# A change to a kernel

A Trainium2 kernel in Tile for eight cores. Each change is traced through the code before it is run; then its result is given, and at the end why.

## The inputs

From the reference program:

~~~python
kernel_name = 'mk_seq_preln_d1_jaxref_r8_5134b7'
~~~

The reference program's inputs, by name, type and shape, before any split over the cores:

~~~text
L0_attn_x: bfloat16 [4, 1024, 128]
L0_attn_time_decay: bfloat16 [128]
L0_attn_time_mix_k: bfloat16 [1, 1, 128]
L0_attn_time_mix_v: bfloat16 [1, 1, 128]
L0_attn_time_mix_r: bfloat16 [1, 1, 128]
L0_attn_Wk: bfloat16 [128, 128]
L0_attn_Wv: bfloat16 [128, 128]
L0_attn_Wr: bfloat16 [128, 128]
L0_attn_Wo: bfloat16 [128, 128]
L0_attn_ln_g: bfloat16 [128]
L0_attn_ln_b: bfloat16 [128]
L0_ffn_ew: bfloat16 [6, 3]
L0_ffn_act_w: bfloat16 [6]
L0_ffn_We: bfloat16 [20, 128, 128]
L0_ffn_be: bfloat16 [20, 128]
L0_ffn_Wq: bfloat16 [6, 128, 128]
L0_ffn_Wk: bfloat16 [6, 128, 128]
L0_ffn_Wv: bfloat16 [6, 128, 128]
L0_ffn_Wo: bfloat16 [6, 128, 128]
L0_ffn_ln_g: bfloat16 [128]
L0_ffn_ln_b: bfloat16 [128]
~~~

## The kernel

This version passes the check below.

~~~python
import concourse.bass as bass
import concourse.tile as tile
from concourse import mybir
from concourse.masks import make_identity
FP = mybir.dt.float32
BF = mybir.dt.bfloat16
ACT = mybir.ActivationFunctionType
ALU = mybir.AluOpType
AX = mybir.AxisListType
NN = 6
GROUPS = [list(range(8))]
def input_shard_spec():
    return {"L0_attn_x": (("core_a", "core_b"), None, None)}
def edges():
    out, lind = [], 0
    for c in range(NN):
        n = min(c + 1, 5)
        s = c - n
        out.append((lind + n - 1, lind, lind + n // 2, c - 1, s, s + n // 2))
        lind += n
    return out
def kernel(tc, ins, outs):
    nc = tc.nc
    out = outs[0]
    V, S, G, T = nc.vector, nc.scalar, nc.gpsimd, nc.tensor
    E = edges()
    pid = nc.partition_id()
    half = pid % 2
    peer = nc.s_assert_within(pid + 1 - half - half, 0, 7)
    from contextlib import ExitStack
    with ExitStack() as st:
        cp = st.enter_context(tc.tile_pool(name="const", bufs=1))
        fr = ExitStack()
        fp = fr.enter_context(tc.tile_pool(name="front", bufs=1))
        xt = cp.tile([128, 8, 128], BF, name="xt")
        nc.sync.dma_start(out=xt[:], in_=ins["L0_attn_x"][0].rearrange("(t p) f -> p t f", p=128))
        w4 = fp.tile([128, 4, 128], BF, name="w4")
        for i, n in enumerate(("Wk", "Wv", "Wr", "Wo")):
            nc.scalar.dma_start(out=w4[:, i, :], in_=ins["L0_attn_" + n][:, :])
        vec = fp.tile([32, 128], BF, name="vec")
        V.memset(vec[:], 0.0)
        for i, n in enumerate(("time_mix_k", "time_mix_v", "time_mix_r")):
            nc.sync.dma_start(out=vec[i : i + 1, :], in_=ins["L0_attn_" + n][0])
        for i, n in enumerate(("time_decay", "ln_g", "ln_b")):
            nc.sync.dma_start(out=vec[3 + i : 4 + i, :], in_=ins["L0_attn_" + n][None, :])
        nc.sync.dma_start(out=vec[6:26, :], in_=ins["L0_ffn_be"][:, :])
        We = fp.tile([128, 20, 128], BF, name="We")
        nc.sync.dma_start(out=We[:], in_=ins["L0_ffn_We"].rearrange("e i o -> i e o"))
        Wq = fp.tile([128, NN, 128], BF, name="Wq")
        Wk = fp.tile([128, NN, 128], BF, name="Wk")
        Wv = fp.tile([128, NN, 128], BF, name="Wv")
        Wo = fp.tile([128, NN, 128], BF, name="Wo")
        for t_, n in ((Wq, "Wq"), (Wk, "Wk"), (Wv, "Wv"), (Wo, "Wo")):
            nc.gpsimd.dma_start(out=t_[:], in_=ins["L0_ffn_" + n].rearrange("c i o -> i c o"))
        ew_b = fp.tile([128, 18], BF, name="ew_b")
        nc.gpsimd.dma_start(out=ew_b[:], in_=ins["L0_ffn_ew"].rearrange("c k -> (c k)").partition_broadcast(128))
        aw_b = fp.tile([128, 6], BF, name="aw_b")
        nc.gpsimd.dma_start(out=aw_b[:], in_=ins["L0_ffn_act_w"][:].partition_broadcast(128))
        gln = cp.tile([128, 128], BF, name="gln")
        nc.gpsimd.dma_start(out=gln[:], in_=ins["L0_ffn_ln_g"][:].partition_broadcast(128))
        bln = cp.tile([128, 128], BF, name="bln")
        nc.gpsimd.dma_start(out=bln[:], in_=ins["L0_ffn_ln_b"][:].partition_broadcast(128))
        idb = cp.tile([128, 128], BF, name="idb")
        make_identity(nc, idb[:])
        ones1 = cp.tile([1, 128], BF, name="ones1")
        V.memset(ones1[:], 1.0)
        kone = cp.tile([128, 1], FP, name="kone")
        V.memset(kone[:], 0.0)
        for j in range(4):
            V.memset(kone[32 * j : 32 * j + 1, :], 1.0)
        ew = cp.tile([128, 6, 3], FP, name="ew")
        V.tensor_copy(ew[:].rearrange("p c k -> p (c k)"), ew_b[:])
        ewq = cp.tile([128, 6], FP, name="ewq")
        V.tensor_scalar(ewq[:], ew[:, :, 0], 0.25, None, op0=ALU.mult)
        aw = cp.tile([128, 6], FP, name="aw")
        V.tensor_copy(aw[:], aw_b[:])
        hT = cp.tile([128, 1024], BF, name="hT")
        x1 = cp.tile([128, 8, 128], FP, name="x1")
        x1o = cp.tile([128, 4, 128], FP, name="x1o")
        Cq = cp.tile([128, NN, 2, 128], BF, name="Cq")
        Ck = cp.tile([128, NN, 2, 128], BF, name="Ck")
        Cv = cp.tile([128, NN, 128], BF, name="Cv")
        WoS = cp.tile([128, NN, 128], BF, name="WoS")
        WeS = cp.tile([128, NN, 128], BF, name="WeS")
        qb = cp.tile([128, NN, 2], FP, name="qb")
        nb = cp.tile([128, NN], FP, name="nb")
        nbrow = cp.tile([1, 128], BF, name="nbrow")
        kaug = [[cp.tile([128, 1024], BF, name=f"ka{c}_{g}") for g in range(2)] for c in range(NN)]
        vaug = [cp.tile([128, 8, 8, 17], BF, name=f"va{c}") for c in range(NN)]
        for c in range(NN):
            G.memset(vaug[c][:], 1.0)
        mw = [[[cp.tile([128, 128], BF, name=f"mw{a}{g}{t}") for t in range(2)] for g in range(2)] for a in range(2)]
        for a in range(2):
            for g in range(2):
                for t in range(2):
                    G.memset(mw[a][g][t][:], 0.0)
        with tc.tile_pool(name="fps", bufs=4, space=bass.MemoryType.PSUM) as pp, tc.tile_pool(
            name="fps1", bufs=2, space=bass.MemoryType.PSUM
        ) as pp1:
            cols_p = pp1.tile([128, 32], BF, name="cols_p", tag="t")
            T.transpose(cols_p[:], vec[:, :], idb[0:32, 0:32])
            cols = fp.tile([128, 32], FP, name="cols")
            V.tensor_copy(cols[:], cols_p[:])
            colsb = fp.tile([128, 32], BF, name="colsb")
            V.tensor_copy(colsb[:], cols_p[:])
            tmc = fp.tile([128, 3], FP, name="tmc")
            V.tensor_scalar(tmc[:], cols[:, 0:3], -1.0, 1.0, op0=ALU.mult, op1=ALU.add)
            td = fp.tile([128, 1], FP, name="td")
            S.activation(td[:], cols[:, 3:4], ACT.Exp)
            wT_p = pp1.tile([128, 4, 128], BF, name="wT_p", tag="t")
            for i in range(4):
                T.transpose(wT_p[:, i, :], w4[:, i, :], idb[:])
            wm = fp.tile([128, 3, 2, 128], BF, name="wm")
            woT = fp.tile([128, 128], BF, name="woT")
            for i in range(3):
                V.tensor_scalar(wm[:, i, 0, :], wT_p[:, i, :], cols[:, i : i + 1], None, op0=ALU.mult)
                V.tensor_scalar(wm[:, i, 1, :], wT_p[:, i, :], tmc[:, i : i + 1], None, op0=ALU.mult)
            V.tensor_copy(woT[:], wT_p[:, 3, :])
            def ln_stats(src, mv, rstd, tiles, a, b):
                stt = fp.tile([128, 8, 6], FP, name="bnst", bufs=2)
                for t in tiles:
                    V.bn_stats(stt[:, t, :], src[:, t, :])
                for t in tiles:
                    V.bn_aggr(mv[:, t, :], stt[:, t, :])
                lo, hi = tiles[0], tiles[-1] + 1
                V.tensor_scalar(rstd[:, lo:hi], mv[:, lo:hi, 1], a, b, op0=ALU.mult, op1=ALU.add)
                S.activation(rstd[:, lo:hi], rstd[:, lo:hi], ACT.Ln)
                S.activation(rstd[:, lo:hi], rstd[:, lo:hi], ACT.Exp, scale=-0.5)
            mv1 = fp.tile([128, 8, 2], FP, name="mv1")
            rs1 = fp.tile([128, 8], FP, name="rs1")
            zT = fp.tile([128, 1025], BF, name="zT")
            V.memset(zT[:, 0:1], 0.0)
            z = fp.tile([128, 8, 128], BF, name="z")
            ek = fp.tile([128, 1024], FP, name="ek")
            kv = fp.tile([128, 1024], FP, name="kv")
            er = fp.tile([128, 1024], FP, name="er")
            den = fp.tile([128, 1024], FP, name="den")
            num = fp.tile([128, 1024], FP, name="num")
            gg = fp.tile([128, 1024], BF, name="gg")
            h = fp.tile([128, 8, 128], BF, name="h")
            mv2 = fp.tile([128, 8, 2], FP, name="mv2")
            rs2 = fp.tile([128, 8], FP, name="rs2")
            eps1 = 1e-5
            for hf in range(2):
                tiles = list(range(4 * hf, 4 * hf + 4))
                ln_stats(xt, mv1, rs1, tiles, 1.0 + eps1, eps1 * eps1)
                for t in tiles:
                    V.tensor_scalar(
                        z[:, t, :], xt[:, t, :], mv1[:, t, 0:1], rs1[:, t : t + 1], op0=ALU.subtract, op1=ALU.mult
                    )
                zp = pp1.tile([128, 4, 128], BF, name="zp", tag="t")
                for i, t in enumerate(tiles):
                    T.transpose(zp[:, i, :], z[:, t, :], idb[:])
                sl = slice(512 * hf, 512 * hf + 512)
                V.tensor_scalar(
                    zT[:, 1 + 512 * hf : 513 + 512 * hf],
                    zp[:].rearrange("p t f -> p (t f)"),
                    cols[:, 4:5],
                    cols[:, 5:6],
                    op0=ALU.mult,
                    op1=ALU.add,
                )
                ps = []
                for i in range(3):
                    p_ = pp.tile([128, 512], FP, name="pkvr", tag="m")
                    T.matmul(p_[:], wm[:, i, 0, :], zT[:, 1 + 512 * hf : 513 + 512 * hf], start=True, stop=False)
                    T.matmul(p_[:], wm[:, i, 1, :], zT[:, 512 * hf : 512 + 512 * hf], start=False, stop=True)
                    ps.append(p_)
                S.activation(ek[:, sl], ps[0][:], ACT.Exp)
                S.activation(er[:, sl], ps[2][:], ACT.Exp, scale=-1.0)
                V.tensor_tensor(out=kv[:, sl], in0=ps[1][:], in1=ek[:, sl], op=ALU.mult)
                tdb = td[:, 0:1].to_broadcast([128, 512])
                for dst, src in ((den, ek), (num, kv)):
                    init = 0.0 if hf == 0 else dst[:, 511:512]
                    V.tensor_tensor_scan(dst[:, sl], tdb, src[:, sl], init, op0=ALU.mult, op1=ALU.add)
                G.tensor_scalar(er[:, sl], er[:, sl], 1.0, 1.0, op0=ALU.mult, op1=ALU.add)
                dd = fp.tile([128, 512], FP, name="dd", bufs=2)
                V.scalar_tensor_tensor(dd[:], den[:, sl], 1e-8, er[:, sl], op0=ALU.add, op1=ALU.mult)
                V.reciprocal(dd[:], dd[:])
                V.tensor_tensor(out=gg[:, sl], in0=num[:, sl], in1=dd[:], op=ALU.mult)
                yp = pp.tile([128, 4, 128], FP, name="yp", tag="m")
                for i, t in enumerate(tiles):
                    T.matmul(yp[:, i, :], gg[:, 128 * t : 128 * t + 128], woT[:], start=True, stop=True)
                V.tensor_tensor(
                    out=x1[:, tiles[0] : tiles[-1] + 1, :], in0=yp[:], in1=xt[:, tiles[0] : tiles[-1] + 1, :], op=ALU.add
                )
                ln_stats(x1, mv2, rs2, tiles, 1.0, 1e-5)
                for t in tiles:
                    V.tensor_scalar(
                        h[:, t, :], x1[:, t, :], mv2[:, t, 0:1], rs2[:, t : t + 1], op0=ALU.subtract, op1=ALU.mult
                    )
                hp = pp1.tile([128, 4, 128], BF, name="hp", tag="t")
                for i, t in enumerate(tiles):
                    T.transpose(hp[:, i, :], h[:, t, :], idb[:])
                off = half * 512 if hf == 0 else 512 - half * 512
                V.tensor_copy(hT[:, bass.ds(off, 512)], hp[:].rearrange("p t f -> p (t f)"))
            G.tensor_copy(x1o[:], x1[:, bass.ds(half * 4, 4), :])
            Wqa = fp.tile([128, NN, 2, 4, 32], BF, name="Wqa")
            Wka = fp.tile([128, NN, 2, 4, 32], BF, name="Wka")
            for a_, w_ in ((Wqa, Wq), (Wka, Wk)):
                G.memset(a_[:], 0.0)
                G.tensor_copy(
                    a_[:].rearrange("p c g j e -> p (c g j) e")[:, :, 1:17],
                    w_[:].rearrange("p c (gj d) -> p (c gj) d", d=16),
                )
            used = sorted({e for r in E for e in r[:3]})
            WeT = fp.tile([128, 20, 128], BF, name="WeT")
            for i0 in range(0, len(used), 4):
                us = used[i0 : i0 + 4]
                wp = pp1.tile([128, 4, 128], BF, name="wp", tag="t")
                for i, e in enumerate(us):
                    T.transpose(wp[:, i, :], We[:, e, :], idb[:])
                for i, e in enumerate(us):
                    S.copy(WeT[:, e, :], wp[:, i, :])
            bias_p = pp1.tile([128, 32], FP, name="bias_p", tag="t")
            for c in range(NN):
                eq, ek_, ev = E[c][:3]
                cq_p = pp.tile([128, 512], FP, name="cq_p", tag="m")
                T.matmul(cq_p[:, 0:256], WeT[:, eq, :], Wqa[:, c].rearrange("p g j e -> p (g j e)"), start=True, stop=True)
                T.matmul(cq_p[:, 256:512], WeT[:, ek_, :], Wka[:, c].rearrange("p g j e -> p (g j e)"), start=True, stop=True)
                cv_p = pp.tile([128, 512], FP, name="cv_p", tag="m")
                T.matmul(cv_p[:, 0:128], WeT[:, ev, :], Wv[:, c, :], start=True, stop=True)
                S.mul(Cq[:, c].rearrange("p g e -> p (g e)"), cq_p[:, 0:256], ewq[:, c : c + 1])
                S.mul(Ck[:, c].rearrange("p g e -> p (g e)"), cq_p[:, 256:512], ew[:, c, 1:2])
                S.mul(Cv[:, c, :], cv_p[:, 0:128], ew[:, c, 2:3])
                for g in range(2):
                    T.matmul(
                        bias_p[:, 2 * c + g : 2 * c + g + 1],
                        Wqa[:, c, g].rearrange("p j e -> p (j e)"),
                        colsb[:, 6 + eq : 7 + eq],
                        start=True,
                        stop=True,
                    )
                T.matmul(bias_p[:, 12 + c : 13 + c], Wv[:, c, :], colsb[:, 6 + ev : 7 + ev], start=True, stop=True)
                G.tensor_scalar(WoS[:, c, :], Wo[:, c, :], aw[:, c : c + 1], 1.0, op0=ALU.mult, op1=ALU.mult)
                G.tensor_scalar(WeS[:, c, :], We[:, eq, :], ew[:, c, 0:1], 1.0, op0=ALU.mult, op1=ALU.mult)
            for g in range(2):
                V.tensor_tensor(
                    out=qb[:, :, g], in0=bias_p[:, 0:12].rearrange("p (c g) -> p c g", g=2)[:, :, g], in1=ewq[:], op=ALU.mult
                )
            bv = fp.tile([128, NN], BF, name="bv")
            V.tensor_tensor(out=bv[:], in0=bias_p[:, 12:18], in1=ew[:, :, 2], op=ALU.mult)
            bo_p = pp1.tile([128, 8], FP, name="bo_p", tag="t")
            for c in range(NN):
                T.matmul(bo_p[:, c : c + 1], WoS[:, c, :], bv[:, c : c + 1], start=True, stop=True)
            for c in range(NN):
                eq = E[c][0]
                V.tensor_scalar(
                    nb[:, c : c + 1], cols[:, 6 + eq : 7 + eq], ew[:, c, 0:1], bo_p[:, c : c + 1], op0=ALU.mult, op1=ALU.add
                )
            nb5 = fp.tile([128, 1], BF, name="nb5")
            V.tensor_copy(nb5[:], nb[:, 5:6])
            br_p = pp1.tile([1, 128], FP, name="br_p", tag="t")
            T.matmul(br_p[:], nb5[:], idb[:], start=True, stop=True)
            V.tensor_copy(nbrow[:], br_p[:])
        fr.close()
        wk = st.enter_context(tc.tile_pool(name="work", bufs=2, reuse_waits="tile"))
        natp = st.enter_context(tc.tile_pool(name="natp", bufs=2, space=bass.MemoryType.PSUM, reuse_waits="tile"))
        stp = st.enter_context(tc.tile_pool(name="stp", bufs=2, space=bass.MemoryType.PSUM, reuse_waits="tile"))
        cxp = st.enter_context(tc.tile_pool(name="cxp", bufs=1, space=bass.MemoryType.PSUM, reuse_waits="tile"))
        msp = st.enter_context(tc.tile_pool(name="msp", bufs=1, space=bass.MemoryType.PSUM, reuse_waits="tile"))
        own = {(-1, a): hT[:, 256 * a : 256 * a + 256] for a in range(2)}
        oth = {(-1, a): hT[:, 512 + 256 * a : 768 + 256 * a] for a in range(2)}
        for c in range(NN - 1):
            for a in range(2):
                own[c, a] = cp.tile([128, 256], BF, name=f"own{c}{a}")[:]
                if c < 3:
                    oth[c, a] = cp.tile([128, 256], BF, name=f"oth{c}{a}")[:]
        def src(n, q):
            return own[n, q] if q < 2 else oth[n, q - 2]
        def make_k(c, g, b):
            n = E[c][4]
            p_ = msp.tile([128, 512], FP, name="kp", tag="m")
            if n == -1:
                T.matmul(p_[:], Ck[:, c, g, :], hT[:, 512 * b : 512 * b + 512], start=True, stop=True)
            else:
                for i in range(2):
                    T.matmul(p_[:, 256 * i : 256 * i + 256], Ck[:, c, g, :], src(n, 2 * b + i), start=True, stop=True)
            S.add(kaug[c][g][:, 512 * b : 512 * b + 512], p_[:], kone[:, 0:1])
        def make_v(c, qs):
            n = E[c][5]
            p_ = msp.tile([128, len(qs), 2, 128], FP, name="vp", tag="m")
            for x, q in enumerate(qs):
                for i in range(2):
                    T.matmul(p_[:, x, i, :], src(n, q)[:, 128 * i : 128 * i + 128], Cv[:, c, :], start=True, stop=True)
            S.copy(
                vaug[c][:, 2 * qs[0] : 2 * qs[0] + 2 * len(qs), :, 0:16],
                p_[:].rearrange("p x t (h d) -> p (x t) h d", d=16),
            )
        qa, qm, cx, pts, cns, cts = {}, {}, {}, {}, {}, {}
        def make_q(c, a):
            qa[c, a] = wk.tile([128, 2, 256], BF, name="qa", bufs=4)
            qp = msp.tile([128, 2, 256], FP, name="qp", tag="m")
            for g in range(2):
                T.matmul(qp[:, g, :], Cq[:, c, g, :], own[c - 1, a], start=True, stop=True)
            for g in range(2):
                S.add(qa[c, a][:, g, :], qp[:, g, :], qb[:, c, g : g + 1])
        def make_qm(c, a, g):
            q2 = msp.tile([128, 256], FP, name="q2", tag="m")
            T.matmul(q2[:], Cq[:, c, g, :], own[c - 1, a], start=True, stop=False)
            for t in range(2):
                T.matmul(q2[:, 128 * t : 128 * t + 128], mw[a][g][t][:], idb[:], start=False, stop=(t == 1))
            qm[c, a, g] = wk.tile([128, 256], BF, name="qm", bufs=3)
            S.add(qm[c, a, g][:], q2[:], qb[:, c, g : g + 1])
        def nat_parts(c, a, g, u):
            j, t = u // 2, u % 2
            rows = slice(32 * j, 32 * j + 17)
            ns = natp.tile([128, 1024], FP, name="ns")
            def mm(b):
                T.matmul(
                    ns[:, 512 * b : 512 * b + 512],
                    qa[c, a][rows, g, 128 * t : 128 * t + 128],
                    kaug[c][g][rows, 512 * b : 512 * b + 512],
                    start=True,
                    stop=True,
                )
            def red():
                V.tensor_reduce(mw[a][g][t][:, 32 * j : 32 * j + 1], ns[:], axis=AX.X, op=ALU.max, negate=True)
            return [lambda: mm(0), lambda: mm(1)], red
        def exp_parts(c, a, g, ue):
            j = ue // 2
            rows = slice(32 * j, 32 * j + 17)
            if ue % 2 == 0:
                pts[c, a, 4 * g + j] = wk.tile([128, 8, 256], BF, name="pt", bufs=16)
            pt = pts[c, a, 4 * g + j]
            mms, exps = [], []
            for x in range(2):
                k2 = 2 * (ue % 2) + x
                sp = stp.tile([128, 2, 256], FP, name="sp")
                for i in range(2):
                    kt = 2 * k2 + i
                    def mm(sp=sp, i=i, kt=kt):
                        T.matmul(
                            sp[:, i, :],
                            kaug[c][g][rows, 128 * kt : 128 * kt + 128],
                            qm[c, a, g][rows, :],
                            start=True,
                            stop=True,
                        )
                    mms.append(mm)
                exps.append(lambda sp=sp, k2=k2: S.activation(pt[:, 2 * k2 : 2 * k2 + 2, :], sp[:], ACT.Exp))
            return mms, exps
        def ctx(c, a, hd):
            if hd == 0:
                cx[c, a] = cxp.tile([128, 2, 8, 17], FP, name="cx")
            pt = pts.pop((c, a, hd))
            for t in range(2):
                for kt in range(8):
                    T.matmul(
                        cx[c, a][:, t, hd, :],
                        pt[:, kt, 128 * t : 128 * t + 128],
                        vaug[c][:, kt, hd, :],
                        start=(kt == 0),
                        stop=(kt == 7),
                    )
        def post0(c, a):
            x_ = cx[c, a]
            rc = wk.tile([128, 2, 8], FP, name="rc")
            V.reciprocal(rc[:], x_[:, :, :, 16])
            cn = cns[c, a] = wk.tile([128, 2, 128], BF, name="cn")
            for t in range(2):
                V.tensor_tensor(
                    out=cn[:, t, :].rearrange("p (h d) -> p h d", d=16),
                    in0=x_[:, t, :, 0:16],
                    in1=rc[:, t, :].unsqueeze(2).to_broadcast([128, 8, 16]),
                    op=ALU.mult,
                )
        def post1(c, a):
            ctp = msp.tile([128, 2, 128], BF, name="ctp", tag="m")
            for t in range(2):
                T.transpose(ctp[:, t, :], cns[c, a][:, t, :], idb[:])
            cts[c, a] = wk.tile([128, 256], BF, name="ct")
            S.copy(cts[c, a][:], ctp[:].rearrange("p t q -> p (t q)"))
        def post2(c, a):
            ct = cts[c, a]
            if c < NN - 1:
                np_ = msp.tile([128, 256], FP, name="np_", tag="m")
                T.matmul(np_[:], WeS[:, c, :], own[c - 1, a], start=True, stop=False)
                T.matmul(np_[:], WoS[:, c, :], ct[:], start=False, stop=True)
                S.add(own[c, a], np_[:], nb[:, c : c + 1])
                if c < 3:
                    exchange(c, a)
                return
            np_ = msp.tile([128, 2, 128], FP, name="nf", tag="m")
            for t in range(2):
                T.matmul(np_[:, t, :], ones1[0:1, :], nbrow[0:1, :], start=True, stop=False)
                T.matmul(np_[:, t, :], own[c - 1, a][:, 128 * t : 128 * t + 128], WeS[:, c, :], start=False, stop=False)
                T.matmul(np_[:, t, :], ct[:, 128 * t : 128 * t + 128], WoS[:, c, :], start=False, stop=True)
            stt = wk.tile([128, 2, 6], FP, name="fst")
            mv = wk.tile([128, 2, 2], FP, name="fmv")
            rs = wk.tile([128, 2], FP, name="frs")
            for t in range(2):
                V.bn_stats(stt[:, t, :], np_[:, t, :])
                V.bn_aggr(mv[:, t, :], stt[:, t, :])
            V.tensor_scalar(rs[:], mv[:, :, 1], 1e-6, None, op0=ALU.add)
            S.activation(rs[:], rs[:], ACT.Ln)
            S.activation(rs[:], rs[:], ACT.Exp, scale=-0.5)
            y = wk.tile([128, 2, 128], FP, name="fy")
            for t in range(2):
                V.tensor_scalar(
                    y[:, t, :], np_[:, t, :], mv[:, t, 0:1], rs[:, t : t + 1], op0=ALU.subtract, op1=ALU.mult
                )
            V.tensor_tensor(out=y[:], in0=y[:], in1=gln[:].unsqueeze(1).to_broadcast([128, 2, 128]), op=ALU.mult)
            V.tensor_tensor(out=y[:], in0=y[:], in1=bln[:].unsqueeze(1).to_broadcast([128, 2, 128]), op=ALU.add)
            fin = wk.tile([128, 2, 128], BF, name="fin")
            V.tensor_tensor(out=fin[:], in0=y[:], in1=x1o[:, 2 * a : 2 * a + 2, :], op=ALU.add)
            every = cp.tile([128, 8, 256], BF, name=f"ev{a}")
            with tc.collective(replica_groups=GROUPS, shared_outs=[every[:]], sems=1) as cc:
                (recv,) = cc.sems
                cc.remote_dma_broadcast_einops(
                    every[:], fin[:].rearrange("p t f -> p (t f)"), remote_sem=recv, repeat="R p f -> S p R f"
                )
                cc.wait_inc(recv, 16, acquire=[every[:]])
            dst = out.rearrange("b (h a t p) f -> a p (b h) t f", h=2, a=2, t=2)[a]
            for t in range(2):
                nc.sync.dma_start(out=dst[:, :, t], in_=every[:, :, 128 * t : 128 * t + 128])
        def exchange(c, a):
            rx = wk.tile([128, 8, 256], BF, name="rx", bufs=2)
            with tc.collective(replica_groups=GROUPS, shared_outs=[rx[:]], sems=1) as cc:
                (recv,) = cc.sems
                cc.remote_dma_broadcast_einops(rx[:], own[c, a], remote_sem=recv, repeat="R p f -> S p R f")
                cc.wait_inc(recv, 16, acquire=[rx[:]])
            G.tensor_copy(oth[c, a], rx[:, bass.ds(peer, 1), :].rearrange("p r f -> p (r f)"))
        phases = [(c, a, g) for c in range(NN) for a in range(2) for g in range(2)]
        NP = len(phases)
        LAG = 10
        misc = {}
        def at(s, u, f):
            misc.setdefault(8 * s + u, []).append(f)
        def kjobs(c):
            return [lambda c=c, g=g, b=b: make_k(c, g, b) for g in range(2) for b in range(2)]
        fill = [lambda: make_v(0, (0, 1)), lambda: make_v(0, (2, 3))] + kjobs(1) + kjobs(2)[:2]
        for i, f in enumerate(fill):
            at(0, i, f)
        at(0, 4, lambda: make_q(0, 1))
        for i, f in enumerate(kjobs(2)[2:]):
            at(1, 3 + 2 * i, f)
        for c, s0 in ((3, 5), (4, 9), (5, 13)):
            for i, f in enumerate(kjobs(c)):
                at(s0 + i // 2, (2, 6)[i % 2], f)
        at(4, 6, lambda: make_v(1, (0,)))
        at(5, 4, lambda: make_v(1, (2,)))
        at(6, 2, lambda: make_v(1, (1,)))
        at(7, 0, lambda: make_v(1, (3,)))
        at(8, 3, lambda: make_v(2, (0, 1)))
        at(8, 5, lambda: make_v(2, (2, 3)))
        at(12, 3, lambda: make_v(3, (0, 1)))
        at(12, 5, lambda: make_v(3, (2, 3)))
        at(16, 3, lambda: make_v(4, (0, 1)))
        at(16, 5, lambda: make_v(4, (2, 3)))
        at(18, 3, lambda: make_v(5, (0, 1)))
        at(18, 5, lambda: make_v(5, (2, 3)))
        for p in range(NP):
            at(p + 1, 1, lambda p=p: make_qm(*phases[p]))
        jobs = []
        ET = mybir.EngineType
        with tc.manual_schedule(engines={ET.PE, ET.Activation, ET.DVE}):
            for b in range(2):
                for g in range(2):
                    make_k(0, g, b)
            make_q(0, 0)
            tick = 0
            while True:
                s, u = divmod(tick, 8)
                e = tick - LAG
                if s >= NP and not jobs and e >= 8 * NP:
                    break
                for f in misc.get(tick, ()):
                    f()
                ready = jobs and tick >= jobs[0][0]
                todo = []
                if ready and jobs[0][1] == "post":
                    todo.append(jobs.pop(0))
                else:
                    n = 0
                    while jobs and tick >= jobs[0][0] and jobs[0][1] == "ctx" and n < 2:
                        todo.append(jobs.pop(0))
                        n += 1
                for x in todo:
                    if x[1] == "post" and x[3] > 0:
                        x[2]()
                nm, red = nat_parts(*phases[s], u) if s < NP else ([], None)
                em, ex = exp_parts(*phases[e // 8], e % 8) if 0 <= e < 8 * NP else ([], [])
                order = [nm[0:1], em[0:1], nm[1:2], em[1:2], em[2:4]]
                for o in order:
                    for f in o:
                        f()
                for f in ex:
                    f()
                if red:
                    red()
                for x in todo:
                    if x[1] == "ctx":
                        x[2]()
                    elif x[3] == 0:
                        x[2]()
                if 0 <= e < 8 * NP and e % 2 == 1:
                    c, a, g = phases[e // 8]
                    hd = 4 * g + (e % 8) // 2
                    t0 = 57 if c == 1 else 0
                    jobs.append((max(tick + 1, t0), "ctx", lambda c=c, a=a, hd=hd: ctx(c, a, hd)))
                    if hd == 7:
                        jobs.append((tick + 1, "post", lambda c=c, a=a: post0(c, a), 0))
                        jobs.append((tick + 1, "post", lambda c=c, a=a: post1(c, a), 1))
                        jobs.append((tick + 1, "post", lambda c=c, a=a: post2(c, a), 2))
                        if c + 1 < NN:
                            jobs.append((tick + 1, "post", lambda c=c, a=a: make_q(c + 1, a), 3))
                tick += 1
~~~

## The check

Each version is built for the chip and then run in the instruction-level simulator with its race detector on. The run must end, and the outputs must be finite and agree with the reference within bounds. A version can fail by a data race, a semaphore race, a deadlock, NaN or inf, wrong values, a read of memory that it has not written, or a refusal by the build. The simulator fills memory that was never written with NaN and refuses most reads of bytes that still belong to an earlier tile. Tile gives a tile its slot at its first write; tiles of one tag take their slots in the order in which the code first writes them, while other ready work may be reordered; a deadlock over slots is found when the kernel is built. The race detector takes semaphore waits and drains, with what follows from them, as order. Queue order serves between TensorE's matmuls and transposes, except in the row-tile case below; on another engine it does not order a compute instruction's write after an earlier compute instruction's read, whatever the distance. It also counts as data races, when nothing orders them, two engines on one PSUM bank and 32-partition quadrant, reads included; two matmuls from different row tiles of one tiling mode into one bank and quadrant; and two Pool instructions in which different Q7 cores both read or both write the same 16 partitions, the cores being counted from each operand's start partition. A wait on an engine's compute instruction covers its earlier compute instructions. Most reads of SBUF or PSUM bytes last written under another tensor's name are refused, padding included.

## Change 1, to the kernel above

~~~diff
--- before.py
+++ after.py
@@ -89,11 +89,10 @@
         vaug = [cp.tile([128, 8, 8, 17], BF, name=f"va{c}") for c in range(NN)]
         for c in range(NN):
             G.memset(vaug[c][:], 1.0)
-        mw = [[[cp.tile([128, 128], BF, name=f"mw{a}{g}{t}") for t in range(2)] for g in range(2)] for a in range(2)]
+        mw = [[cp.tile([128, 2, 4, 32], BF, name=f"mw{a}{g}") for g in range(2)] for a in range(2)]
         for a in range(2):
             for g in range(2):
-                for t in range(2):
-                    G.memset(mw[a][g][t][:], 0.0)
+                G.memset(mw[a][g][:], 0.0)
         with tc.tile_pool(name="fps", bufs=4, space=bass.MemoryType.PSUM) as pp, tc.tile_pool(
             name="fps1", bufs=2, space=bass.MemoryType.PSUM
         ) as pp1:
@@ -299,37 +298,42 @@
             q2 = msp.tile([128, 256], FP, name="q2", tag="m")
             T.matmul(q2[:], Cq[:, c, g, :], own[c - 1, a], start=True, stop=False)
             for t in range(2):
-                T.matmul(q2[:, 128 * t : 128 * t + 128], mw[a][g][t][:], idb[:], start=False, stop=(t == 1))
+                T.matmul(q2[:, 128 * t : 128 * t + 128], mw[a][g][:, t].rearrange("p j e -> p (j e)"), idb[:], start=False, stop=(t == 1))
             qm[c, a, g] = wk.tile([128, 256], BF, name="qm", bufs=3)
             S.add(qm[c, a, g][:], q2[:], qb[:, c, g : g + 1])
+        pmx = {}
         def nat_parts(c, a, g, u):
-            j, t = u // 2, u % 2
-            rows = slice(32 * j, 32 * j + 17)
-            ns = natp.tile([128, 1024], FP, name="ns")
-            def mm(b):
+            pr, t, kh = u // 4, (u // 2) % 2, u % 2
+            if u == 0:
+                pmx[c, a, g] = wk.tile([128, 2, 2, 4], FP, name="pm", bufs=3)
+            pm = pmx[c, a, g]
+            ns = natp.tile([128, 2, 512], FP, name="ns")
+            def mm(i):
+                rows = slice(64 * pr + 32 * i, 64 * pr + 32 * i + 32)
                 T.matmul(
-                    ns[:, 512 * b : 512 * b + 512],
+                    ns[:, i, :],
                     qa[c, a][rows, g, 128 * t : 128 * t + 128],
-                    kaug[c][g][rows, 512 * b : 512 * b + 512],
+                    kaug[c][g][rows, 512 * kh : 512 * kh + 512],
                     start=True,
                     stop=True,
                 )
             def red():
-                V.tensor_reduce(mw[a][g][t][:, 32 * j : 32 * j + 1], ns[:], axis=AX.X, op=ALU.max, negate=True)
+                V.tensor_reduce(pm[:, kh, t, 2 * pr : 2 * pr + 2], ns[:], axis=AX.X, op=ALU.max, negate=True)
+                if u == 7:
+                    V.tensor_tensor(out=mw[a][g][:, :, :, 0], in0=pm[:, 0], in1=pm[:, 1], op=ALU.min)
             return [lambda: mm(0), lambda: mm(1)], red
         def exp_parts(c, a, g, ue):
-            j = ue // 2
-            rows = slice(32 * j, 32 * j + 17)
-            if ue % 2 == 0:
-                pts[c, a, 4 * g + j] = wk.tile([128, 8, 256], BF, name="pt", bufs=16)
-            pt = pts[c, a, 4 * g + j]
+            pr = ue // 4
+            if ue % 4 == 0:
+                pts[c, a, 2 * g + pr] = wk.tile([128, 8, 2, 256], BF, name="pt", bufs=6)
+            pt = pts[c, a, 2 * g + pr]
             mms, exps = [], []
             for x in range(2):
-                k2 = 2 * (ue % 2) + x
+                kt = 2 * (ue % 4) + x
                 sp = stp.tile([128, 2, 256], FP, name="sp")
                 for i in range(2):
-                    kt = 2 * k2 + i
                     def mm(sp=sp, i=i, kt=kt):
+                        rows = slice(64 * pr + 32 * i, 64 * pr + 32 * i + 32)
                         T.matmul(
                             sp[:, i, :],
                             kaug[c][g][rows, 128 * kt : 128 * kt + 128],
@@ -338,21 +342,20 @@
                             stop=True,
                         )
                     mms.append(mm)
-                exps.append(lambda sp=sp, k2=k2: S.activation(pt[:, 2 * k2 : 2 * k2 + 2, :], sp[:], ACT.Exp))
+                exps.append(lambda sp=sp, kt=kt: S.activation(pt[:, kt], sp[:], ACT.Exp))
             return mms, exps
-        def ctx(c, a, hd):
-            if hd == 0:
+        def ctx(c, a, hd, t):
+            if hd == 0 and t == 0:
                 cx[c, a] = cxp.tile([128, 2, 8, 17], FP, name="cx")
-            pt = pts.pop((c, a, hd))
-            for t in range(2):
-                for kt in range(8):
-                    T.matmul(
-                        cx[c, a][:, t, hd, :],
-                        pt[:, kt, 128 * t : 128 * t + 128],
-                        vaug[c][:, kt, hd, :],
-                        start=(kt == 0),
-                        stop=(kt == 7),
-                    )
+            pt = pts[c, a, hd // 2]
+            for kt in range(8):
+                T.matmul(
+                    cx[c, a][:, t, hd, :],
+                    pt[:, kt, hd % 2, 128 * t : 128 * t + 128],
+                    vaug[c][:, kt, hd, :],
+                    start=(kt == 0),
+                    stop=(kt == 7),
+                )
         def post0(c, a):
             x_ = cx[c, a]
             rc = wk.tile([128, 2, 8], FP, name="rc")
@@ -423,7 +426,7 @@
             G.tensor_copy(oth[c, a], rx[:, bass.ds(peer, 1), :].rearrange("p r f -> p (r f)"))
         phases = [(c, a, g) for c in range(NN) for a in range(2) for g in range(2)]
         NP = len(phases)
-        LAG = 10
+        LAG = 12
         misc = {}
         def at(s, u, f):
             misc.setdefault(8 * s + u, []).append(f)
@@ -451,7 +454,7 @@
         at(18, 3, lambda: make_v(5, (0, 1)))
         at(18, 5, lambda: make_v(5, (2, 3)))
         for p in range(NP):
-            at(p + 1, 1, lambda p=p: make_qm(*phases[p]))
+            at(p + 1, 2, lambda p=p: make_qm(*phases[p]))
         jobs = []
         ET = mybir.EngineType
         with tc.manual_schedule(engines={ET.PE, ET.Activation, ET.DVE}):
@@ -467,22 +470,14 @@
                     break
                 for f in misc.get(tick, ()):
                     f()
-                ready = jobs and tick >= jobs[0][0]
                 todo = []
-                if ready and jobs[0][1] == "post":
+                while jobs and tick >= jobs[0][0] and len(todo) < (5 if len(jobs) + len(todo) > 4 else 2):
+                    if jobs[0][1] == "post" and any(x[1] == "post" for x in todo):
+                        break
                     todo.append(jobs.pop(0))
-                else:
-                    n = 0
-                    while jobs and tick >= jobs[0][0] and jobs[0][1] == "ctx" and n < 2:
-                        todo.append(jobs.pop(0))
-                        n += 1
-                for x in todo:
-                    if x[1] == "post" and x[3] > 0:
-                        x[2]()
                 nm, red = nat_parts(*phases[s], u) if s < NP else ([], None)
                 em, ex = exp_parts(*phases[e // 8], e % 8) if 0 <= e < 8 * NP else ([], [])
-                order = [nm[0:1], em[0:1], nm[1:2], em[1:2], em[2:4]]
-                for o in order:
+                for o in (nm[0:1], em[0:2], nm[1:2], em[2:4]):
                     for f in o:
                         f()
                 for f in ex:
@@ -490,19 +485,17 @@
                 if red:
                     red()
                 for x in todo:
-                    if x[1] == "ctx":
-                        x[2]()
-                    elif x[3] == 0:
-                        x[2]()
-                if 0 <= e < 8 * NP and e % 2 == 1:
+                    x[2]()
+                if 0 <= e < 8 * NP and e % 4 == 3:
                     c, a, g = phases[e // 8]
-                    hd = 4 * g + (e % 8) // 2
                     t0 = 57 if c == 1 else 0
-                    jobs.append((max(tick + 1, t0), "ctx", lambda c=c, a=a, hd=hd: ctx(c, a, hd)))
+                    for hd in (4 * g + (e % 8) // 4 * 2, 4 * g + (e % 8) // 4 * 2 + 1):
+                        for t in range(2):
+                            jobs.append((max(tick + 1, t0), "ctx", lambda c=c, a=a, hd=hd, t=t: ctx(c, a, hd, t)))
                     if hd == 7:
-                        jobs.append((tick + 1, "post", lambda c=c, a=a: post0(c, a), 0))
-                        jobs.append((tick + 1, "post", lambda c=c, a=a: post1(c, a), 1))
-                        jobs.append((tick + 1, "post", lambda c=c, a=a: post2(c, a), 2))
+                        jobs.append((tick + 1, "post", lambda c=c, a=a: post0(c, a)))
+                        jobs.append((tick + 1, "post", lambda c=c, a=a: post1(c, a)))
+                        jobs.append((tick + 1, "post", lambda c=c, a=a: post2(c, a)))
                         if c + 1 < NN:
-                            jobs.append((tick + 1, "post", lambda c=c, a=a: make_q(c + 1, a), 3))
+                            jobs.append((tick + 1, "post", lambda c=c, a=a: make_q(c + 1, a)))
                 tick += 1
~~~

### Trace

1. Hunks in order.
- `mw`: eight [128,128] BF tiles become four [128,2,4,32] BF tiles, with one `G.memset` each.
- `make_qm`: the stationary operand is now `mw[a][g][:, t]`, flattened to 128 columns.
- `nat_parts`: u now means (pair, t, key half). `ns` is [128,2,512], rows are `64*pr+32*i` with length 32, `pm` (tag "pm", bufs=3) is new, and u==7 adds a `V.tensor_tensor` min.
- `exp_parts`: `pt` is [128,8,2,256] with bufs=6. `sp` keeps its shape, but index i now selects the head, and so the rows.
- `ctx`: one call per (hd, t); `pts` is no longer popped.
- `LAG` goes from 10 to 12, and `make_qm` moves to sub-tick 2.
- Job loop: up to 5 or 2 jobs per tick, all run after the reduction; matmul order is nm0, em0-1, nm1, em2-3.

2. `mw` contents. The memset zeroes all 256 columns of each tile, and the min writes only `mw[a][g][:, :, :, 0]`, which is columns 0, 32, 64 and 96 of each t. Those are the columns the old `32 * j : 32 * j + 1` writes filled. The min of two negated maxima is the negated overall max. `pm[:, kh, t, 2*pr:2*pr+2]` is written for all eight (pr, t, kh) by u=7, so the min reads only written elements. Its inputs `pm[:, 0]` and `pm[:, 1]` are [128,2,4] in SBUF, matching the output, and both start at partition 0. This closes.

3. Does widening the rows from 17 to 32 admit garbage? `make_k` writes all 128 partitions of `kaug` and `make_q` all 128 of `qa`. `Wqa` and `Wka` are zeroed outside columns 1 to 16, so rows 17 to 31 of each group carry zero weights. `kone` is 1 only at rows 0, 32, 64 and 96. In `qm`, the columns of `mw` outside 0, 32, 64 and 96 are zero. Rows 17 to 31 therefore contribute zero.

4. Is `qm` ready in time? Phase p reduces last at tick 8p+7, `make_qm` is at 8(p+1)+2 = 8p+10, and its exp starts at 8p+12. For p=0 these are 7, 10 and 12. For p=23 they are 191, 194 and 196. With bufs=3, a phase's last read is at 8p+19, while the fourth `qm` is made at 8p+34. This closes.

5. The `ns` banks. [128,2,512] FP is 4096 bytes, so i=0 fills one bank and i=1 the next. At u=0 the rows are 0:32 into the first bank and 32:64 into the second. The two row tiles use different banks. A slot returns after two tiles, and the next matmul waits on the DVE reduction that itself waited on both matmuls. That orders the reuse.

6. The `sp` banks. `sp = stp.tile([128, 2, 256], FP, name="sp")` is 2·256·4 = 2048 bytes, exactly one bank, with each i half of it. Now `rows = slice(64 * pr + 32 * i, 64 * pr + 32 * i + 32)` sits inside `mm`. The first trip, e=0 at tick 12, has pr=0 and kt=0:
- em0 reads `kaug[0][0][0:32, 0:128]` with `qm[0,0,0][0:32]`, and writes `sp[:, 0, :]`, columns 0 to 255 of the bank.
- em1 reads rows 32:64 and writes `sp[:, 1, :]`, columns 256 to 511 of the same bank.
Both outputs cover 128 partitions, hence all four quadrants. Formerly `rows` came from j alone, so both matmuls used one row tile. Is anything placed between em0 and em1? The order `(nm[0:1], em[0:2], nm[1:2], em[2:4])` issues them back to back on TensorE.

7. Could a wait order them? em1's inputs are `kaug` and `qm`, written by ScalarE, and neither write depends on em0. The exp that consumes `sp` is issued after em[2:4], so its semaphore cannot stand between em0 and em1. Queue order alone remains. The Trainium skill's PSUM page says different row tiles cannot access one PSUM bank at the same time and that software must synchronise them. It records error 1004 for such writes at four or more fp32 columns per matmul, and here there are 256. The column halves being disjoint gives no protection, since the collision is per bank and quadrant. The check's exception to TensorE queue order is exactly this case. The suspicion stands.

8. A middle trip, e=4 at tick 16: pr=1, rows 64:96 and then 96:128, into one `sp` bank. The last trip, e=191 at tick 203: rows 64:96 and 96:128 again. Every pair repeats the pattern, so no schedule avoids it.

9. Would a slot deadlock at build come first? `pt` is allocated every 4 ticks. For c=1 the first four are at ticks 44, 48, 52 and 56, while its ctx jobs wait for tick 57. Twelve jobs are queued then: 5 run at 57, 5 at 58 and 2 at 59. At most about five of the six slots are live, and the c=0 leftovers drain by tick 47. No cycle shows.

10. Post timing. For a=0 of card c, the last pair ends at tick 32c+27. At 32c+28, four ctx jobs and `post0` run (eight queued, limit 5), `post1` runs at 29, `post2` at 30 and `make_q` at 31. Nat for (c+1, 0) starts at 32c+32. For c=1, tick 59 empties the backlog before appending, so `make_q(2,0)` is at 63, before 64. For a=1 it lands at 32c+47, before 32c+48. `make_v(1,(1,))` at tick 50 follows `post2(0,1)` at 46.

11. `cx` is 2·8·17·4 = 1088 bytes, one bank. Its groups run one after another, each closing before the next starts. `post0` reads it before the next `cx` is first written, in traced order. PSUM totals 4+2+1+1 = 8 banks. In SBUF, `pt` falls from 16·4096 to 6·8192 bytes per partition, and `pm` adds 3·64 bytes before padding. Space closes.

12. New operands: `tensor_reduce` reads PSUM and writes FP to SBUF. The `mw[a][g][:, t]` view is contiguous. Matmul row starts are 0, 32, 64 and 96 with length 32. None of these gives a refusal.

13. Weighing. Values, slots, space and job order all close. What remains is certain on every schedule from tick 12: em0 and em1 of each `sp` come from row tiles 32 rows apart and write one bank and all its quadrants with only queue order between them. The forecast is that the race detector reports a PSUM bank conflict between the two TensorE writes to `sp`.

Verdict before the run: it fails with a data race (chance of passing: 3 in 100).

### Result

The version failed with a data race.

~~~text
concourse.bass_interp.WorkerRaceCondition: Worker process crashed during simulation: 1 (exit code 1), 2 (exit code 1), 3 (exit code 1), 4 (exit code 1), 5 (exit code 1), 6 (exit code 1), 7 (exit code 1), 8 (exit code 1)
Worker 1 raised bass_rust.PsumBankConflict: PSUM bank conflict (core 0): PE WRITE(sp_703) and the earlier PE WRITE(sp_703) both use PSUM bank 4, partitions 0-31, and nothing orders them: the earlier instruction is PE instruction #302 and engine PE is only synchronized with PE instructions through #292. PSUM collision: two Tensor Engine matmuls from different row tiles (stationary operands at SBUF partitions 0 and 32, tiling mode 32x128) write the same PSUM bank quadrant (partitions 0-127 and 0-127) without ordering. The PE array runs different row tiles of one tiling mode concurrently; on trn2 [cut]
Prior Instruction I-706 :  PE Matmult out=[dt.float32@sp_703_set:[[512, 128], [1, 256]]] in=[dt.bfloat16@qm_688_set:[[256, 32], [1, 256]], dt.bfloat16@ka0_0_194_set:[[1024, 32], [1, 128]]] start_tensor_calc=True stop_tensor_calc=True tile_size=(32, 128) tile_position=(0, 0) ldweights=False  layer=timed_kernel
Current Instruction I-707 :  PE Matmult out=[dt.float32@sp_703_set+256:[[512, 128], [1, 256]]] in=[dt.bfloat16@qm_688_set+8192:[[256, 32], [1, 256]], dt.bfloat16@ka0_0_194_set+32768:[[1024, 32], [1, 128]]] start_tensor_calc=True stop_tensor_calc=True tile_size=(32, 128) tile_position=(32, 0) ldweights=False  update:S[PE_88]+=3 layer=timed_kernel
Prior Instruction Traceback:
File "kernel.py", line 482, in kernel
f()
File "kernel.py", line 337, in mm
T.matmul(
~~~

## Trying a fix

Steps 6 and 7 of the trace found this fault: the matmuls I-706 and I-707, with stationary operands at partitions 0 and 32, both write sp_703 in bank 4. A repair has to give each head's row tile its own bank.

~~~diff
--- before.py
+++ after.py
@@ -329,12 +329,13 @@
             pt = pts[c, a, 2 * g + pr]
             mms, exps = [], []
+            k0 = 2 * (ue % 4)
+            sps = [stp.tile([128, 2, 256], FP, name="sp") for i in range(2)]
             for x in range(2):
-                kt = 2 * (ue % 4) + x
-                sp = stp.tile([128, 2, 256], FP, name="sp")
+                kt = k0 + x
                 for i in range(2):
-                    def mm(sp=sp, i=i, kt=kt):
+                    def mm(sp=sps[i], x=x, i=i, kt=kt):
                         rows = slice(64 * pr + 32 * i, 64 * pr + 32 * i + 32)
                         T.matmul(
-                            sp[:, i, :],
+                            sp[:, x, :],
                             kaug[c][g][rows, 128 * kt : 128 * kt + 128],
                             qm[c, a, g][rows, :],
@@ -343,5 +344,6 @@
                         )
                     mms.append(mm)
-                exps.append(lambda sp=sp, kt=kt: S.activation(pt[:, kt], sp[:], ACT.Exp))
+            for i in range(2):
+                exps.append(lambda sp=sps[i], i=i: S.activation(pt[:, k0 : k0 + 2, i, :], sp[:], ACT.Exp))
             return mms, exps
         def ctx(c, a, hd, t):
~~~

Each sp bank now takes two key tiles of one head, so both of its matmuls share a row tile and queue order serves; the alternation of heads stays. Reuse waits for the exp that follows both writes. PSUM stays at 8 banks. Both slots are now first written before em[2:4], but the previous tick's exps free them. The strided exp output covers every pt element once. The remaining risk is a second fault hidden after tick 12. Chance of passing: 88 in 100.

The patched version passed the check.

The pass confirms that one bank per row tile cures the fault; the patched version was not run on a chip. The plan above said that a repair has to do this, but a wait between the two writes would also meet the rule, at the cost of their overlap. No order beyond the need is added, and the heads still alternate. Given up is some slack: the first exp now needs em2, where em0 and em1 sufficed, and the second `sp` slot must be free by em1 rather than em2. `ns` already gives each row tile its own bank.

## Why change 1 failed

The deciding rule, in the message and on the PSUM page of the Trainium skill alike, is that different row tiles of one tiling mode may not write one bank and quadrant unordered. Before the change, `rows` came from `j = ue // 2`, so both halves of an `sp` tile used one row tile and queue order was enough. A chip would be harmed too, by the skill's measurement; this kernel was not run on one.

The trace in hindsight. The forecast was right. Step 6 decided it, and step 7 showed that no wait could stand between the two writes; the message confirms the pair at the first trip. The new `nat_parts`, the `mw` layout, the job loop and LAG = 12 are untouched by the repair, and the patched version that holds them passes, which supports steps 2 to 5 and 10. It also keeps the six `pt` tiles of 8192 bytes whose slots step 9 counted. The failing version was built and simulated, so its build found no slot deadlock, and the patched version found none either.

To carry over. When a change makes the matmuls that fill one PSUM tile take operands from different 32-partition row groups, check that different row tiles of one tiling mode write different banks or quadrants, or that something besides queue order stands between their writes, because disjoint columns and TensorE queue order do not protect them.
